# Software-pipelining the forward transform: the H transform, group statistics and spectrum copies of image n interleaved with the W transform of image n+1

A Trainium2 kernel in raw Bass, reviewed for correctness before it was run.

## The reference

~~~python
import numpy as np
import jax
import jax.numpy as jnp
def _softmax(x, axis=-1):
    return jax.nn.softmax(x, axis=axis)
def _gelu(x):
    return jax.nn.gelu(x, approximate=True)
def _silu(x):
    return jax.nn.silu(x)
def _sigmoid(x):
    return jax.nn.sigmoid(x)
def _layernorm(x, axis=-1, eps=1e-5):
    m = jnp.mean(x, axis=axis, keepdims=True)
    v = jnp.var(x, axis=axis, keepdims=True)
    return (x - m) / jnp.sqrt(v + eps)
def _scatter_add(tgt, idx, src, axis=0):
    return tgt.at[idx].add(src)
def _segment_sum(src, seg, n):
    return jax.ops.segment_sum(src, seg, n)
kernel_name = 'mk_conv_preact_d1_conv_nhwc64_7823ad'
def setup_inputs(seed: int = 0):
    np.random.seed(seed)
    _w = jnp.asarray
    def _rec_inputs():
        import jax
        import jax.numpy as jnp
        _gk = jax.random.key(seed)
        x = -0.000125 + 0.9999 * jax.random.normal(jax.random.fold_in(_gk, 1), (8, 256, 256, 64), jnp.float32)
        return x
    x = _rec_inputs()
    def _L0_conv_setup():
        import jax, jax.numpy as jnp
        import numpy as np
        N, R, IN_DIM, OUT_DIM, MODE = (8, 256, 64, 64, 32)
        key = jax.random.key(seed)
        k_x, k_w0, k_w1, k_rw, k_rb = jax.random.split(key, 5)
        scale = 1.0 / (IN_DIM * OUT_DIM) * np.sqrt(IN_DIM + OUT_DIM)
        return {'x': jax.random.normal(k_x, (N, R, R, IN_DIM), dtype=jnp.float32), 'w0': jax.random.normal(k_w0, (MODE, MODE, IN_DIM, OUT_DIM, 2), dtype=jnp.float32) * scale, 'w1': jax.random.normal(k_w1, (MODE, MODE, IN_DIM, OUT_DIM, 2), dtype=jnp.float32) * scale, 'res_w': jax.random.normal(k_rw, (IN_DIM, OUT_DIM), dtype=jnp.float32) * 0.05, 'res_b': jax.random.normal(k_rb, (OUT_DIM,), dtype=jnp.float32) * 0.05}
    _L0_conv_all = _L0_conv_setup()
    _L0_conv_in = {k: v for k, v in _L0_conv_all.items() if k in ('w0', 'w1', 'res_w', 'res_b', )}
    del _L0_conv_all
    return {
        "x": x,
        "L0_conv_w0": _L0_conv_in["w0"],
        "L0_conv_w1": _L0_conv_in["w1"],
        "L0_conv_res_w": _L0_conv_in["res_w"],
        "L0_conv_res_b": _L0_conv_in["res_b"],
    }
def reference(x, L0_conv_w0, L0_conv_w1, L0_conv_res_w, L0_conv_res_b):
    import jax
    import jax.numpy as jnp
    def _L0_conv_ref(x, w0, w1, res_w, res_b):
        import jax, jax.numpy as jnp
        import numpy as np
        N, R, IN_DIM, OUT_DIM, MODE = (8, 256, 64, 64, 32)
        n, r, _, in_dim = x.shape
        m = w0.shape[0]
        rc = r // 2 + 1
        out_dim = w0.shape[3]
        res = jnp.einsum('nhwi,io->nhwo', x, res_w) + res_b
        xt = jnp.transpose(x, (0, 3, 1, 2))
        x_ft = jnp.fft.rfft2(xt, s=(r, r), norm='ortho')
        blk0 = x_ft[:, :, :m, :m]
        blk1 = x_ft[:, :, r - m:, :m]
        W0 = w0[..., 0] + 1j * w0[..., 1]
        W1 = w1[..., 0] + 1j * w1[..., 1]
        out0 = jnp.einsum('nixy,xyio->noxy', blk0, W0)
        out1 = jnp.einsum('nixy,xyio->noxy', blk1, W1)
        out_ft = jnp.zeros((n, out_dim, r, rc), dtype=out0.dtype)
        out_ft = out_ft.at[:, :, :m, :m].set(out0)
        out_ft = out_ft.at[:, :, r - m:, :m].set(out1)
        y = jnp.fft.irfft2(out_ft, s=(r, r), norm='ortho')
        y = jnp.transpose(y, (0, 2, 3, 1))
        return jax.nn.silu(y + res)
    def _gn(v, G=32, eps=1e-5):
        B_, H_, W_, C_ = v.shape
        g = v.reshape(B_, H_, W_, G, C_ // G)
        m = jnp.mean(g, axis=(1, 2, 4), keepdims=True)
        s = jnp.var(g, axis=(1, 2, 4), keepdims=True)
        return ((g - m) / jnp.sqrt(s + eps)).reshape(v.shape)
    def _ln_c(v, eps=1e-6):
        m = jnp.mean(v, axis=-1, keepdims=True)
        s = jnp.var(v, axis=-1, keepdims=True)
        return (v - m) / jnp.sqrt(s + eps)
    def _ln_t(v, eps=1e-5):
        m = jnp.mean(v, axis=-1, keepdims=True)
        s = jnp.var(v, axis=-1, keepdims=True)
        return (v - m) / jnp.sqrt(s + eps)
    def _to_tokens(v):
        B_, H_, W_, C_ = v.shape
        return v.reshape(B_, H_ * W_, C_)
    def _from_tokens(t, like):
        return t.reshape(like.shape)
    x = x + _L0_conv_ref(_gn(x), L0_conv_w0, L0_conv_w1, L0_conv_res_w, L0_conv_res_b)
    return x
_drawn_inputs = setup_inputs
def setup_inputs(seed=0):
    import zlib
    import numpy as np
    out = dict(_drawn_inputs(seed))
    spreads = {}
    factors = {'L0_conv_w0': 8.0, 'L0_conv_w1': 8.0}
    for name, (base, spread) in spreads.items():
        noise = np.random.default_rng([zlib.crc32(name.encode()), seed]).standard_normal(out[name].shape)
        drawn = base * np.exp(spread * noise) if base else spread * noise
        out[name] = jnp.asarray(drawn.astype(out[name].dtype))
    for name, factor in factors.items():
        out[name] = (out[name] * factor).astype(out[name].dtype)
    return out
~~~

## The kernel before

This version passed the check below.

~~~python
from contextlib import ExitStack
import numpy as np
import concourse.bass as bass
from concourse import mybir
N, R, C, MODE = 8, 256, 64, 32
P = 128
KW, KH = MODE, 2 * MODE
KP = KW // 2
GROUPS, EPS = 32, 1e-5
CHUNK = 16
CHUNKS = R // CHUNK
HALF = CHUNK // 2
ROW = 2 * C
CELL = CHUNK * ROW
XSLOTS = 8
BANK = 512
STATROWS = 64
MACROS = R // STATROWS
PER_MACRO = STATROWS // CHUNK
FILLS = C // 4
GK = KW // 4
AFILLS = C // 4
UNITS = R // HALF
OSLOTS = 4
T_FW, T_GH, T_EH, T_EW, T_ID, T_MASK = 0, 128, 640, 1152, 1408, 1536
T_ALL = 1568
E_SCALE, H_SCALE = 2.0 ** 20, 2.0 ** 8
TINY = 2.0 ** -60
POWER_BITS = 0x7F800000
def constant_table():
    t = np.zeros((P, T_ALL))
    w = 2 * np.arange(P)[:, None] + np.arange(2)[None, :]
    kw = np.arange(KW)
    a = 2 * np.pi * w[:, :, None] * kw / R
    t[:, T_FW:T_GH] = (np.stack([np.cos(a), -np.sin(a)], 2) / R).reshape(P, -1)
    kh = np.concatenate([np.arange(MODE), np.arange(R - MODE, R)])
    q = np.arange(P)
    h = (q // HALF)[:, None] * CHUNK + np.arange(2)[None, :] * HALF + (q % HALF)[:, None]
    b = 2 * np.pi * ((h[:, :, None] * kh) % R) / R
    g = np.stack([np.stack([np.cos(b), -np.sin(b)], 2), np.stack([np.sin(b), np.cos(b)], 2)], 2)
    t[:, T_GH:T_EH] = g.reshape(P, -1)
    d = 2 * np.pi * ((kh[:, None] * np.arange(R)) % R) / R
    e = np.stack([np.stack([np.cos(d), np.sin(d)], 1), np.stack([-np.sin(d), np.cos(d)], 1)], 0)
    t[:, T_EH:T_EW] = e.reshape(P, -1)
    order = np.array([GK * tt + gk for gk in range(GK) for tt in range(4)])
    f = 2 * np.pi * order[:, None, None] * w.T[None] / R
    s = np.where(order == 0, 1.0, 2.0)[:, None, None] / R
    ew = np.concatenate([s * np.cos(f), -s * np.sin(f)] * 2, 0)
    t[:, T_EW:T_ID] = E_SCALE * ew.reshape(P, -1)
    t[:, T_ID:T_MASK] = np.eye(P)
    t[:, T_MASK:] = (q[:, None] % C) // (C // GROUPS) == np.arange(GROUPS)
    return t.astype(np.float32)
def spectral_layer(nc, x, w0, w1, res_w, res_b, table, out):
    fp32, fp16, int32 = mybir.dt.float32, mybir.dt.float16, mybir.dt.int32
    ALU = mybir.AluOpType
    ACT = mybir.ActivationFunctionType
    AX = mybir.AxisListType
    ds = bass.ds
    x_rows = x.rearrange("n h (p two) c -> p (n h) (two c)", two=2)
    out_rows = out.rearrange("n h (p two) c -> p (n h) (two c)", two=2)
    w0_rows = w0.rearrange("x (q two) i o r -> (two i) x q (o r)", two=2)
    w1_rows = w1.rearrange("x (q two) i o r -> (two i) x q (o r)", two=2)
    mixed = nc.dram_tensor("mixed_modes", [KH, P, 4 * C], fp32).ap()
    mixed_in = mixed.rearrange("k p f -> p k f")
    peaks_dram = nc.dram_tensor("peaks", [P, 1], fp32).ap()
    mixed_out = mixed.rearrange("k (g n r) f -> n r k g f", g=GK, n=N)
    with ExitStack() as ctx:
        def sb(name, shape, dtype=fp32):
            return ctx.enter_context(nc.sbuf_tensor(name, shape, dtype))
        def sem(name):
            return ctx.enter_context(nc.semaphore(name))
        ring = sb("ring", [P, XSLOTS, CELL])
        work = sb("work", [P, 2, C * P])
        spectrum = sb("spectrum", [P, KH, KP, N, 2])
        const = sb("const", [P, T_ALL])
        ones = sb("ones", [P, P])
        w_block = sb("w_block", [P, P])
        w_scaled = sb("w_scaled", [P, P])
        cells = sb("cells", [P, MACROS, GROUPS, 6])
        spread = sb("spread", [P, MACROS, GROUPS, 2])
        sums = sb("sums", [P, GROUPS])
        mean = sb("mean", [P, GROUPS])
        rstd = sb("rstd", [P, GROUPS])
        var = sb("var", [P, GROUPS])
        root = sb("root", [P, GROUPS])
        picked = sb("picked", [P, GROUPS])
        chan = sb("chan", [P, 4])
        scale_all = sb("scale_all", [P, N])
        shift_all = sb("shift_all", [P, N])
        dc_all = sb("dc_all", [P, N])
        ew = sb("ew", [P, 2, 2, P], fp16)
        bias = sb("bias", [1, 2 * C])
        span = sb("span", [P, 8])
        spare = sb("spare", [P, 4])
        psum = ctx.enter_context(nc.psum_tensor("psum", [P, 8, BANK], fp32))
        fw = const[:, T_FW:T_GH].rearrange("p (two m) -> p two m", two=2)
        gh = const[:, T_GH:T_EH].rearrange("p (a r m) -> p a r m", a=2, r=2)
        eh = const[:, T_EH:T_EW].rearrange("p (r h) -> p r h", r=2)
        ew_full = const[:, T_EW:T_ID].rearrange("p (two m) -> p two m", two=2)
        ident = const[:, T_ID:T_MASK]
        mask = const[:, T_MASK:T_ALL]
        x_slot = [ring[:, s, :].rearrange("p (h f) -> p h f", f=ROW) for s in range(XSLOTS)]
        w_slot = [ring[:, s, :].rearrange("p (q o r) -> p q o r", q=KP, r=2) for s in range(XSLOTS)]
        rows_w = work[:, 0, :].rearrange("p (c h) -> p c h", c=C)
        rows_h = work[:, 1, :].rearrange("p (m c) -> p m c", c=C)
        blocks = work[:, 0, 0:4 * KP * 2 * 2 * N * 2].rearrange(
            "p (b q v k n r) -> p b q v k n r", b=4, q=KP, v=2, k=2, n=N)
        mix_out = work[:, 1, 0:4 * 2 * 4 * C].rearrange("p (m k f) -> p m k f", m=4, k=2)
        o_slot = [work[:, 0, s * CELL:(s + 1) * CELL].rearrange("p (h f) -> p h f", f=ROW) for s in range(OSLOTS)]
        flat = spectrum[:, :, :, :, :].rearrange("p a b c d -> p (a b c d)")
        rows_back = flat[:, 0:R * C // 2].bitcast(fp16).rearrange("p (h o) -> p h o", o=C)
        at = R * C // 2
        modes = flat[:, at:at + KW * C].rearrange("p (k o) -> p k o", o=C)
        at += KW * C
        xt = [flat[:, at + b * 2 * BANK:at + (b + 1) * 2 * BANK] for b in range(2)]
        at += 4 * BANK
        peaks = flat[:, at:at + P]
        correction = flat[0:1, at + P:at + P + N * C].rearrange("p (n o) -> p n o", o=C)
        S_PEAK, S_TOP, S_INV, S_POW, S_H, S_Z, S_UNZ, S_NOW = range(8)
        consts_loaded = sem("consts_loaded")
        w_cleared = sem("w_cleared")
        res_loaded = sem("res_loaded")
        ones_set = sem("ones_set")
        x1_loaded = [sem(f"x1_loaded{s}") for s in range(XSLOTS)]
        fw_done = sem("fw_done")
        rows_w_copied = sem("rows_w_copied")
        turned = sem("turned")
        rows_h_copied = sem("rows_h_copied")
        fh_done = sem("fh_done")
        spectrum_copied = sem("spectrum_copied")
        stats_done = sem("stats_done")
        dve_step = sem("dve_step")
        sums_ready = sem("sums_ready")
        totals_ready = sem("totals_ready")
        totals_read = sem("totals_read")
        var_ready = sem("var_ready")
        root_ready = sem("root_ready")
        chan_ready = sem("chan_ready")
        blocks_cleared = sem("blocks_cleared")
        w_loaded = [sem(f"w_loaded{s}") for s in range(XSLOTS)]
        blocks_ready = sem("blocks_ready")
        mix_done = sem("mix_done")
        mix_banks = sem("mix_banks")
        mixed_stored = [sem(f"mixed_stored{m}") for m in range(4)]
        modes_loaded = sem("modes_loaded")
        shifts_summed = sem("shifts_summed")
        correction_ready = sem("correction_ready")
        peak_ready = sem("peak_ready")
        peak_stored = sem("peak_stored")
        peaks_loaded = sem("peaks_loaded")
        scale_ready = sem("scale_ready")
        weights_ready = sem("weights_ready")
        prep_step = sem("prep_step")
        ih_done = sem("ih_done")
        hi_copied = sem("hi_copied")
        lo_copied = sem("lo_copied")
        x2_loaded = [sem(f"x2_loaded{s}") for s in range(OSLOTS)]
        xt_done = sem("xt_done")
        xt_banks = sem("xt_banks")
        z_done = sem("z_done")
        z_banks = sem("z_banks")
        added = sem("added")
        stored = [sem(f"stored{s}") for s in range(OSLOTS)]
        block = ctx.enter_context(nc.Block())
        @block.sync
        def _(sp):
            sp.dma_start(const[:, :], table).then_inc(consts_loaded, 16)
            for s in range(4):
                for free in (stored[s], mixed_stored[s]):
                    sp.dma_start(spare[0:1, 2:3], table[0:1, 0:1]).then_inc(free, 16)
                    sp.wait_ge(free, 16)
            sp.wait_ge(w_cleared, 1)
            for b in range(2):
                sp.dma_start(w_block[b * C:(b + 1) * C, b * C:(b + 1) * C], res_w).then_inc(res_loaded, 16)
            sp.dma_start(bias[0:1, 0:C], res_b.rearrange("(a o) -> a o", a=1)).then_inc(res_loaded, 16)
            def load_x(s, row, loaded):
                for part in range(2):
                    sp.dma_start(x_slot[s][:, HALF * part:HALF * (part + 1), :],
                                 x_rows[:, ds(row + HALF * part, HALF), :]).then_inc(loaded[s], 16)
            for s in range(XSLOTS):
                load_x(s, s * CHUNK, x1_loaded)
            def refill(n, macro):
                chunks = sp.snap(CHUNKS * n + PER_MACRO * (macro + 1))
                sp.wait_ge(stats_done, chunks)
                sp.wait_ge(fw_done, chunks)
                for j in range(PER_MACRO):
                    s = (macro % 2) * PER_MACRO + j
                    load_x(s, R * n + STATROWS * (macro + 2) + CHUNK * j, x1_loaded)
            with sp.Fori(0, N - 1) as n:
                for macro in range(MACROS):
                    refill(n, macro)
            for macro in range(MACROS - 2):
                refill(N - 1, macro)
            def load_weights(s, it):
                rows = w0_rows if s < 4 else w1_rows
                for part in range(2):
                    sp.dma_start(ring[:, s, part * CELL // 2:(part + 1) * CELL // 2].rearrange(
                                     "p (a q f) -> p a q f", a=1, f=2 * C),
                                 rows[:, ds(4 * it + s % 4, 1), part * KP // 2:(part + 1) * KP // 2, :]
                                 ).then_inc(w_loaded[s], 16)
            for macro in range(2):
                sp.wait_ge(stats_done, CHUNKS * (N - 1) + PER_MACRO * (MACROS - 1 + macro))
                sp.wait_ge(fw_done, CHUNKS * (N - 1) + PER_MACRO * (MACROS - 1 + macro))
                for s in range(4 * macro, 4 * macro + 4):
                    load_weights(s, 0)
            with sp.Fori(0, 7) as it:
                for s in range(XSLOTS):
                    sp.wait_ge(mix_done, 4 + 8 * it + s + 1)
                    load_weights(s, it + 1)
            for s in range(OSLOTS):
                sp.wait_ge(mix_done, 4 + KH - 8 + s + 1)
                load_x(s, s * CHUNK, x2_loaded)
            with sp.Fori(0, N * CHUNKS // OSLOTS - 1) as four:
                for s in range(OSLOTS):
                    sp.wait_ge(added, OSLOTS * four + s + 1)
                    load_x(s, CHUNK * (OSLOTS * four + s + OSLOTS), x2_loaded)
                    sp.dma_start(out_rows[:, ds(CHUNK * (OSLOTS * four + s), CHUNK), :], o_slot[s]
                                 ).then_inc(stored[s], 16)
            last = N * CHUNKS - OSLOTS
            for s in range(OSLOTS):
                sp.wait_ge(added, last + s + 1)
                sp.dma_start(out_rows[:, CHUNK * (last + s):CHUNK * (last + s + 1), :], o_slot[s]
                             ).then_inc(stored[s], 16)
            for s in range(OSLOTS):
                sp.wait_ge(stored[s], 16 * (N * CHUNKS // OSLOTS + 1))
        @block.gpsimd
        def _(pool):
            pool.memset(w_block[:, :], 0.0).then_inc(w_cleared, 1)
            pool.memset(ones[:, :], 1.0).then_inc(ones_set, 1)
            for m in range(4):
                pool.wait_ge(mixed_stored[m], 16 * 9)
            def load_modes(n):
                for ri in range(2):
                    pool.dma_start(modes[ri * KH:(ri + 1) * KH].rearrange("p (g t) o -> p g (t o)", t=4),
                                   mixed_out[n, ri]).then_inc(modes_loaded, 16)
            load_modes(0)
            with pool.Fori(0, N - 1) as n:
                pool.wait_ge(ih_done, AFILLS * (n + 1))
                load_modes(n + 1)
        @block.scalar
        def _(act):
            act.wait_ge(consts_loaded, 16)
            nc.scalar.copy(spare[:, 0:1], const[:, 0:1]).then_inc(mix_banks, 4)
            nc.scalar.copy(spare[:, 1:2], const[:, 0:1]).then_inc(z_banks, 2)
            with act.Fori(0, N) as n:
                for k in range(CHUNKS):
                    act.wait_ge(fw_done, CHUNKS * n + k + 1)
                    nc.scalar.copy(rows_w[:, :, HALF * k:HALF * (k + 1)],
                                   psum[:, k % 2, :].rearrange("p (h c) -> p c h", c=C)).then_inc(rows_w_copied, 1)
                for f in range(FILLS):
                    act.wait_ge(turned, FILLS * n + f + 1)
                    nc.scalar.copy(rows_h[:, :, 4 * f:4 * f + 4],
                                   psum[:, 2 + f % 2, :].rearrange("p (c m) -> p m c", c=4)).then_inc(rows_h_copied, 1)
                act.wait_ge(var_ready, n + 1)
                nc.scalar.activation(root[:, :], var[:, :], ACT.Sqrt).then_inc(root_ready, 1)
                act.wait_ge(fh_done, 4 * (n + 1))
                act.wait_ge(chan_ready, n + 1)
                for b in range(4):
                    nc.scalar.activation(spectrum[:, :, 4 * b:4 * b + 4, n, :].rearrange("p k q r -> p q r k"),
                                         psum[:, 4 + b, :].rearrange("p (q r k) -> p q r k", q=4, r=2),
                                         ACT.Identity, scale=chan[:, 0:1]).then_inc(spectrum_copied, 1)
            def mix_copy(it, m):
                act.wait_ge(mix_done, 4 + 8 * it + 2 * m + 2)
                act.wait_ge(mixed_stored[m], 16 * (it + 1))
                nc.scalar.copy(mix_out[:, m, :, :], psum[:, m, :].rearrange("p (k f) -> p k f", k=2)
                               ).then_inc(mix_banks, 1)
                act.wait_ge(mix_banks, 4 + 4 * it + m + 1)
                kh = 4 * it + 2 * m if m < 2 else 4 * it + MODE + 2 * (m - 2)
                act.dma_start(mixed_in[:, ds(kh, 2), :], mix_out[:, m, :, :]).then_inc(mixed_stored[m], 16)
            with act.Fori(0, 8) as it:
                for m in range(4):
                    mix_copy(it, m)
            def silu(n, it, v):
                unit = UNITS * n + 8 * it + v
                s = v // 2
                if v % 2 == 0:
                    act.wait_ge(stored[s], 16 * (4 * n + it + 1))
                act.wait_ge(z_done, unit + 1)
                bank = 2 * (v % 2)
                nc.scalar.activation(
                    o_slot[s][:, HALF * (v % 2):HALF * (v % 2 + 1), :],
                    psum[:, bank:bank + 2, :].rearrange("p b (h f) -> p (b h) f", f=ROW),
                    ACT.Silu, scale=span[:, S_NOW:S_NOW + 1]).then_inc(z_banks, 1)
            def copy_hi(n):
                for f in range(AFILLS):
                    act.wait_ge(ih_done, AFILLS * n + f + 1)
                    for half in range(2):
                        rows = slice(C * half, C * (half + 1))
                        o = 32 * half + 2 * f
                        ins = nc.scalar.activation(rows_back[rows, :, o:o + 2],
                                                   psum[rows, f % 4, :].rearrange("p (o h) -> p h o", o=2),
                                                   ACT.Identity, scale=span[rows, S_H:S_H + 1])
                    ins.then_inc(hi_copied, 1)
            def store_peak(n):
                act.wait_ge(peak_ready, n + 1)
                act.dma_start(peaks_dram, span[:, S_PEAK:S_PEAK + 1]).then_inc(peak_stored, 16)
            def load_peaks(n):
                act.wait_ge(peak_stored, 16 * (n + 1))
                act.dma_start(peaks, peaks_dram.rearrange("p a -> (p a)").partition_broadcast(P)
                              ).then_inc(peaks_loaded, 16)
            def silus(n, it, ahead=False):
                for v in range(8):
                    silu(n, it, v)
                    if ahead and v == 2:
                        store_peak(n + 1)
                    if ahead and v == 3:
                        load_peaks(n + 1)
            def begin(n):
                act.wait_ge(scale_ready, n + 1)
                copy_hi(n)
                act.wait_ge(weights_ready, n + 1)
            store_peak(0)
            load_peaks(0)
            begin(0)
            with act.Fori(0, N - 1) as n:
                with act.Fori(0, 3) as it:
                    silus(n, it)
                silus(n, 3, ahead=True)
                begin(n + 1)
            with act.Fori(0, 4) as it:
                silus(N - 1, it)
        @block.vector
        def _(dve):
            dve.wait_ge(res_loaded, 48)
            nc.vector.tensor_scalar(bias[0:1, 0:C], bias[0:1, 0:C], float(R), None, ALU.mult).then_inc(xt_banks, 2)
            dve.wait_ge(consts_loaded, 16)
            nc.vector.tensor_copy(ew[:, 0, :, :], ew_full).then_inc(prep_step, 1)
            dve.wait_ge(prep_step, 1)
            nc.vector.tensor_tensor(ew[:, 1, :, :], ew_full, ew[:, 0, :, :], ALU.subtract).then_inc(prep_step, 1)
            steps = [0]
            STEPS = 14
            def step(n, ins):
                steps[0] += 1
                ins.then_inc(dve_step, 1)
                dve.wait_ge(dve_step, STEPS * n + steps[0])
            means = cells[:, :, :, 1:5:3]
            moments = cells[:, :, :, 2:6:3]
            with dve.Fori(0, N) as n:
                for macro in range(MACROS):
                    for j in range(PER_MACRO):
                        dve.wait_ge(x1_loaded[(macro % 2) * PER_MACRO + j], 32 * (2 * n + macro // 2 + 1))
                    s = (macro % 2) * PER_MACRO
                    rows = ring[:, s:s + PER_MACRO, :].rearrange("p s (h two c) -> p (s h) two c", two=2, c=C)
                    for g in range(GROUPS):
                        ins = nc.vector.bn_stats(cells[:, macro, g, :], rows[:, :, :, 2 * g:2 * g + 2])
                    ins.then_inc(stats_done, PER_MACRO)
                dve.wait_ge(stats_done, CHUNKS * (n + 1))
                nc.vector.tensor_reduce(sums[:, :], means.rearrange("p m g s -> p g m s"), AX.XY, ALU.add
                                        ).then_inc(sums_ready, 1)
                dve.wait_ge(totals_ready, 2 * n + 1)
                step(n, nc.vector.tensor_scalar(mean[:, :], psum[:, 2, 0:GROUPS],
                                                1.0 / (P * MACROS * 2), None, ALU.mult))
                step(n, nc.vector.tensor_tensor(
                    spread[:, :, :, :], means,
                    mean[:, :].rearrange("p (a g b) -> p a g b", a=1, b=1).to_broadcast([P, MACROS, GROUPS, 2]),
                    ALU.subtract))
                step(n, nc.vector.tensor_tensor(spread[:, :, :, :], spread[:, :, :, :], spread[:, :, :, :], ALU.mult))
                step(n, nc.vector.scalar_tensor_tensor(spread[:, :, :, :], spread[:, :, :, :],
                                                       float(STATROWS * 2), moments, ALU.mult, ALU.add))
                nc.vector.tensor_reduce(sums[:, :], spread[:, :, :, :].rearrange("p m g s -> p g m s"), AX.XY, ALU.add
                                        ).then_inc(sums_ready, 1)
                dve.wait_ge(totals_ready, 2 * n + 2)
                nc.vector.tensor_scalar(var[:, :], psum[:, 3, 0:GROUPS], 1.0 / (R * R * (C // GROUPS)), EPS,
                                        ALU.mult, ALU.add).then_inc(var_ready, 1)
                dve.wait_ge(root_ready, n + 1)
                step(n, nc.vector.reciprocal(rstd[:, :], root[:, :]))
                step(n, nc.vector.tensor_tensor(root[:, :], rstd[:, :], rstd[:, :], ALU.mult))
                step(n, nc.vector.tensor_tensor(root[:, :], root[:, :], var[:, :], ALU.mult))
                step(n, nc.vector.tensor_scalar(root[:, :], root[:, :], -0.5, 1.5, ALU.mult, ALU.add))
                step(n, nc.vector.tensor_tensor(rstd[:, :], rstd[:, :], root[:, :], ALU.mult))
                step(n, nc.vector.tensor_tensor(picked[:, :], rstd[:, :], mask, ALU.mult))
                step(n, nc.vector.tensor_reduce(chan[:, 0:1], picked[:, :], AX.X, ALU.add))
                step(n, nc.vector.tensor_tensor(picked[:, :], mean[:, :], mask, ALU.mult))
                step(n, nc.vector.tensor_reduce(chan[:, 1:2], picked[:, :], AX.X, ALU.add))
                step(n, nc.vector.tensor_tensor(chan[:, 2:3], chan[:, 0:1], chan[:, 1:2], ALU.mult))
                nc.vector.tensor_scalar(scale_all[:, ds(n, 1)], chan[:, 0:1], 1.0, None, ALU.mult)
                nc.vector.tensor_scalar(shift_all[:, ds(n, 1)], chan[:, 2:3], 1.0, None, ALU.mult)
                nc.vector.tensor_scalar(dc_all[:, ds(n, 1)], chan[:, 2:3], -float(R), None, ALU.mult
                                        ).then_inc(chan_ready, 1)
                assert steps[0] == STEPS
            dve.wait_ge(fh_done, 4 * N)
            dve.wait_ge(rows_h_copied, FILLS * N)
            nc.vector.memset(blocks.rearrange("p b q v k n r -> p (b q v k n r)"), 0.0).then_inc(blocks_cleared, 1)
            dve.wait_ge(spectrum_copied, 4 * N)
            nc.vector.tensor_tensor(spectrum[0:C, 0, 0, :, 0], spectrum[0:C, 0, 0, :, 0], dc_all[0:C, :], ALU.add
                                    ).then_inc(blocks_cleared, 1)
            dve.wait_ge(blocks_cleared, 2)
            with dve.Fori(0, 8) as it:
                for s in range(8):
                    dve.wait_ge(mix_done, 8 * it + s + 1)
                    kh = 4 * it + s if s < 4 else 4 * it + MODE + s - 4
                    for half in range(2):
                        rows = slice(C * half, C * (half + 1))
                        z = spectrum[rows, kh, :, :, :]
                        b = blocks[rows, s % 4, :, :, half, :, :]
                        nc.vector.tensor_scalar(b[:, :, 0], z, 1.0, None, ALU.mult)
                        nc.vector.tensor_scalar(b[:, :, 1, :, 0], z[:, :, :, 1], -1.0, None, ALU.mult)
                        ins = nc.vector.tensor_scalar(b[:, :, 1, :, 1], z[:, :, :, 0], 1.0, None, ALU.mult)
                    ins.then_inc(blocks_ready, 1)
            def xt_copy(n, it, v):
                dve.wait_ge(xt_done, UNITS * n + 8 * it + v + 1)
                nc.vector.tensor_copy(xt[v % 2].rearrange("p (b f) -> p b f", b=2),
                                      psum[:, 4 + 2 * (v % 2):6 + 2 * (v % 2), :]).then_inc(xt_banks, 1)
            def add_x(n, it, v):
                dve.wait_ge(z_banks, UNITS * n + 8 * it + v + 3)
                rows = slice(HALF * (v % 2), HALF * (v % 2 + 1))
                s = v // 2
                ins = nc.vector.tensor_tensor(o_slot[s][:, rows, :], o_slot[s][:, rows, :], x_slot[s][:, rows, :],
                                              ALU.add)
                if v % 2:
                    ins.then_inc(added, 1)
            def units(n, it, last=False, ahead=False):
                for v in range(8):
                    if not (last and v == 7):
                        xt_copy(n, it, v + 1) if v < 7 else xt_copy(n, it + 1, 0)
                    if ahead and v == 1:
                        find_peak(n + 1)
                    if ahead and v == 5:
                        find_scale(n + 1)
                    add_x(n, it, v)
            PREP = 8
            prepared = [0]
            def prep(n, ins):
                prepared[0] += 1
                ins.then_inc(prep_step, 1)
                dve.wait_ge(prep_step, 2 + PREP * n + prepared[0])
            def col(k):
                return span[:, k:k + 1]
            def find_peak(n):
                prepared[0] = 0
                prep(n, nc.vector.tensor_scalar(bias[0:1, C:2 * C].rearrange("p (a o) -> p a o", a=1),
                                                correction[:, ds(n, 1), :], 1.0, None, ALU.mult))
                dve.wait_ge(modes_loaded, 32 * (n + 1))
                prep(n, nc.vector.tensor_tensor(modes[0:1, 0, :], modes[0:1, 0, :], bias[0:1, C:2 * C], ALU.add))
                nc.vector.tensor_reduce(col(S_PEAK), modes.rearrange("p k o -> p (k o)"), AX.X, ALU.max,
                                        apply_absolute_value=True).then_inc(peak_ready, 1)
            def find_scale(n):
                dve.wait_ge(peaks_loaded, 16 * (n + 1))
                prep(n, nc.vector.tensor_reduce(col(S_TOP), peaks, AX.X, ALU.max))
                prep(n, nc.vector.tensor_scalar(col(S_TOP), col(S_TOP), TINY, None, ALU.max))
                prep(n, nc.vector.reciprocal(col(S_INV), col(S_TOP)))
                prep(n, nc.vector.tensor_scalar(col(S_POW).bitcast(int32), col(S_INV).bitcast(int32), POWER_BITS, None,
                                                ALU.bitwise_and))
                prep(n, nc.vector.tensor_scalar(col(S_Z), col(S_POW), H_SCALE * E_SCALE, None, ALU.mult))
                prep(n, nc.vector.reciprocal(col(S_UNZ), col(S_Z)))
                nc.vector.tensor_scalar(col(S_H), col(S_POW), H_SCALE, None, ALU.mult).then_inc(scale_ready, 1)
                assert prepared[0] == PREP
            def begin(n):
                xt_copy(n, 0, 0)
                nc.vector.tensor_scalar(col(S_NOW), col(S_UNZ), 1.0, None, ALU.mult)
                nc.vector.tensor_scalar(chan[:, 0:1], scale_all[:, ds(n, 1)], 1.0, None, ALU.mult
                                        ).then_inc(dve_step, 1)
                dve.wait_ge(dve_step, STEPS * N + 2 * n + 1)
                nc.vector.tensor_scalar(chan[:, 1:2], chan[:, 0:1], col(S_Z), None, ALU.mult).then_inc(dve_step, 1)
                dve.wait_ge(dve_step, STEPS * N + 2 * n + 2)
                nc.vector.tensor_scalar(w_scaled[:, :], w_block[:, :], chan[:, 1:2], None, ALU.mult
                                        ).then_inc(weights_ready, 1)
                dve.wait_ge(scale_ready, n + 1)
                for f in range(AFILLS):
                    dve.wait_ge(hi_copied, AFILLS * n + f + 1)
                    for half in range(2):
                        rows = slice(C * half, C * (half + 1))
                        other = slice(C * (1 - half), C * (2 - half))
                        o = 32 * half + 2 * f
                        ins = nc.vector.scalar_tensor_tensor(
                            rows_back[other, :, o:o + 2], psum[rows, f % 4, :].rearrange("p (o h) -> p h o", o=2),
                            span[rows, S_H:S_H + 1], rows_back[rows, :, o:o + 2], ALU.mult, ALU.subtract)
                    ins.then_inc(lo_copied, 1)
            dve.wait_ge(shifts_summed, N)
            nc.vector.scalar_tensor_tensor(
                correction, psum[0:1, 4, :].rearrange("p (n o) -> p n o", o=C), -float(R),
                bias[0:1, 0:C].rearrange("p (a o) -> p a o", a=1).to_broadcast([1, N, C]), ALU.mult, ALU.add
            ).then_inc(correction_ready, 1)
            dve.wait_ge(correction_ready, 1)
            find_peak(0)
            find_scale(0)
            begin(0)
            with dve.Fori(0, N - 1) as n:
                with dve.Fori(0, 3) as it:
                    units(n, it)
                units(n, 3, last=True, ahead=True)
                begin(n + 1)
            with dve.Fori(0, 3) as it:
                units(N - 1, it)
            units(N - 1, 3, last=True)
        @block.tensor
        def _(pe):
            pe.wait_ge(consts_loaded, 16)
            pe.wait_ge(ones_set, 1)
            nc.tensor.matmul(psum[:, 0, 0:P], ones[:, :], ones[:, :], start=True, stop=True).then_inc(mix_done, 4)
            def total(n, which):
                pe.wait_ge(sums_ready, 2 * n + which + 1)
                nc.tensor.matmul(psum[:, 2 + which, 0:GROUPS], ones[:, :], sums[:, :], start=True, stop=True
                                 ).then_inc(totals_ready, 1)
            with pe.Fori(0, N) as n:
                for k in range(CHUNKS):
                    if k >= 2:
                        pe.wait_ge(rows_w_copied, CHUNKS * n + k - 1)
                    pe.wait_ge(x1_loaded[k % XSLOTS], 32 * (2 * n + k // XSLOTS + 1))
                    for two in range(2):
                        for half in range(2):
                            ins = nc.tensor.matmul(
                                psum[half * C:(half + 1) * C, k % 2, :], fw[:, two, :],
                                x_slot[k % XSLOTS][:, HALF * half:HALF * (half + 1), two * C:(two + 1) * C],
                                start=two == 0, stop=two == 1)
                    ins.then_inc(fw_done, 1)
                pe.wait_ge(rows_w_copied, CHUNKS * (n + 1))
                for f in range(FILLS):
                    if f >= 2:
                        pe.wait_ge(rows_h_copied, FILLS * n + f - 1)
                    for c in range(4):
                        ins = nc.tensor.transpose(psum[:, 2 + f % 2, c * P:(c + 1) * P], rows_w[:, 4 * f + c, :], ident)
                    ins.then_inc(turned, 1)
                pe.wait_ge(rows_h_copied, FILLS * (n + 1))
                for q in range(KP):
                    for half in range(2):
                        for ri in range(2):
                            for odd in range(2):
                                m = half * 2 * KW + ri * KW + 2 * q + odd
                                ins = nc.tensor.matmul(psum[odd * C:(odd + 1) * C, 4 + q // 4, (q % 4) * P:(q % 4 + 1) * P],
                                                       rows_h[:, m, :], gh[:, half, ri, :],
                                                       start=(half, ri) == (0, 0), stop=(half, ri) == (1, 1))
                    if q % 4 == 3:
                        ins.then_inc(fh_done, 1)
                    if q in (0, 4):
                        total(n, q // 4)
            pe.wait_ge(chan_ready, N)
            pe.wait_ge(spectrum_copied, 4 * N)
            for n in range(N):
                nc.tensor.matmul(psum[0:1, 4, n * C:(n + 1) * C], shift_all[:, n:n + 1], w_block[:, 0:C],
                                 start=True, stop=True).then_inc(shifts_summed, 1)
            with pe.Fori(0, 8) as it:
                for s in range(8):
                    pe.wait_ge(blocks_ready, 8 * it + s + 1)
                    pe.wait_ge(w_loaded[s], 32 * (it + 1))
                    if s % 2 == 0:
                        pe.wait_ge(mix_banks, 4 * it + s // 2 + 1)
                    for t in range(4):
                        for v in range(2):
                            for g in range(4):
                                ins = nc.tensor.matmul(
                                    psum[32 * g:32 * (g + 1), s // 2, (4 * (s % 2) + t) * C:(4 * (s % 2) + t + 1) * C],
                                    blocks[:, s % 4, 4 * t + g, v, :, :, :].rearrange("p k n r -> p (k n r)"), w_slot[s][:, 4 * t + g, :, v],
                                    start=v == 0, stop=v == 1)
                    ins.then_inc(mix_done, 1)
            def transpose_x(n, it, v):
                s = v // 2
                if v % 2 == 0:
                    pe.wait_ge(x2_loaded[s], 32 * (4 * n + it + 1))
                pe.wait_ge(xt_banks, UNITS * n + 8 * it + v + 1)
                for row in range(HALF):
                    ins = nc.tensor.transpose(psum[:, 4 + 2 * (v % 2) + row // 4, (row % 4) * P:(row % 4 + 1) * P],
                                              x_slot[s][:, HALF * (v % 2) + row, :], ident)
                ins.then_inc(xt_done, 1)
            def sum_unit(n, it, v):
                pe.wait_ge(xt_banks, UNITS * n + 8 * it + v + 3)
                pe.wait_ge(z_banks, UNITS * n + 8 * it + v + 1)
                if v == 0:
                    pe.wait_ge(weights_ready, n + 1)
                    pe.wait_ge(hi_copied, AFILLS * (n + 1))
                    pe.wait_ge(lo_copied, AFILLS * (n + 1))
                for four in range(2):
                    row = HALF * (8 * it + v) + 4 * four
                    z = psum[:, 2 * (v % 2) + four, :].rearrange("p (h two o) -> p h two o", two=2, o=C)
                    for two in range(2):
                        for part in range(2):
                            nc.tensor.matmul(z[:, :, two, :], ew[:, part, two, :], rows_back[:, ds(row, 4), :],
                                             start=(two, part) == (0, 0), stop=False, skip_group_check=True)
                    for h in range(4):
                        c0 = (4 * four + h) * P
                        ins = nc.tensor.matmul(z[:, h, :, :], xt[v % 2][:, c0:c0 + P], w_scaled[:, :],
                                               start=False, stop=h == 3, skip_group_check=True)
                ins.then_inc(z_done, 1)
            def units(n, it, last):
                for v in range(8):
                    if not (last and v == 7):
                        transpose_x(n, it, v + 1) if v < 7 else transpose_x(n, it + 1, 0)
                    sum_unit(n, it, v)
            pe.wait_ge(mix_banks, 4 + 4 * 8)
            pe.wait_ge(correction_ready, 1)
            pe.wait_ge(prep_step, 2)
            with pe.Fori(0, N) as n:
                transpose_x(n, 0, 0)
                pe.wait_ge(peak_ready, n + 1)
                pe.wait_ge(z_banks, UNITS * n + 2)
                for f in range(AFILLS):
                    if f >= 4:
                        pe.wait_ge(hi_copied, AFILLS * n + f - 3)
                        pe.wait_ge(lo_copied, AFILLS * n + f - 3)
                    for o in range(2):
                        for half in range(2):
                            for ri in range(2):
                                tile = 2 * half + ri
                                ins = nc.tensor.matmul(psum[32 * tile:32 * (tile + 1), f % 4, o * R:(o + 1) * R],
                                                       modes[:, :, 32 * half + 2 * f + o], eh[:, ri, :],
                                                       start=True, stop=True)
                    ins.then_inc(ih_done, 1)
                with pe.Fori(0, 3) as it:
                    units(n, it, False)
                units(n, 3, True)
def kernel(x, L0_conv_w0, L0_conv_w1, L0_conv_res_w, L0_conv_res_b):
    import concourse.bacc as bacc
    from concourse.bass_utils import run_bass_kernel_spmd
    nc = bacc.Bacc("TRN2", target_bir_lowering=False, num_devices=1)
    arrays, args = {}, []
    for name, a in (("x", x), ("w0", L0_conv_w0), ("w1", L0_conv_w1), ("res_w", L0_conv_res_w),
                    ("res_b", L0_conv_res_b), ("table", constant_table())):
        a = np.ascontiguousarray(a)
        arrays[name] = a
        args.append(nc.dram_tensor(name, a.shape, mybir.dt.from_np(a.dtype), kind="ExternalInput").ap())
    out = nc.dram_tensor("out", (N, R, R, C), mybir.dt.float32, kind="ExternalOutput").ap()
    spectral_layer(nc, *args, out)
    return run_bass_kernel_spmd(nc, [arrays], core_ids=[0]).results[0]["out"]
~~~

## The change

The forward phase used to finish one image on all engines before it began the next. The new version peels image 0, then runs seven trips in which the tensor engine alternates `along_w(n + 1, k)` with `along_h(n, k)`. The scalar engine fits the square root and the four spectrum copies of image n between row copies of image n+1, at the places named by `ROOT_AT` and `SPECTRUM_AT`. The vector engine splits the statistics into `head` and `tail`, with the first `measure` of the next image between them, so the loads and the other engines keep moving; the last image is drained after the loop.

~~~diff
--- before.py
+++ after.py
@@ -21,8 +21,9 @@
 GK = KW // 4
 AFILLS = C // 4
 UNITS = R // HALF
 OSLOTS = 4
+ROOT_AT, SPECTRUM_AT = 9, (11, 12, 13, 15)
 T_FW, T_GH, T_EH, T_EW, T_ID, T_MASK = 0, 128, 640, 1152, 1408, 1536
 T_ALL = 1568
 E_SCALE, H_SCALE = 2.0 ** 20, 2.0 ** 8
 TINY = 2.0 ** -60
@@ -241,25 +242,40 @@
         def _(act):
             act.wait_ge(consts_loaded, 16)
             nc.scalar.copy(spare[:, 0:1], const[:, 0:1]).then_inc(mix_banks, 4)
             nc.scalar.copy(spare[:, 1:2], const[:, 0:1]).then_inc(z_banks, 2)
-            with act.Fori(0, N) as n:
-                for k in range(CHUNKS):
-                    act.wait_ge(fw_done, CHUNKS * n + k + 1)
-                    nc.scalar.copy(rows_w[:, :, HALF * k:HALF * (k + 1)],
-                                   psum[:, k % 2, :].rearrange("p (h c) -> p c h", c=C)).then_inc(rows_w_copied, 1)
+            def copy_rows_w(n, k):
+                act.wait_ge(fw_done, CHUNKS * n + k + 1)
+                nc.scalar.copy(rows_w[:, :, HALF * k:HALF * (k + 1)],
+                               psum[:, k % 2, :].rearrange("p (h c) -> p c h", c=C)).then_inc(rows_w_copied, 1)
+            def copy_rows_h(n):
                 for f in range(FILLS):
                     act.wait_ge(turned, FILLS * n + f + 1)
                     nc.scalar.copy(rows_h[:, :, 4 * f:4 * f + 4],
                                    psum[:, 2 + f % 2, :].rearrange("p (c m) -> p m c", c=4)).then_inc(rows_h_copied, 1)
+            def take_root(n):
                 act.wait_ge(var_ready, n + 1)
                 nc.scalar.activation(root[:, :], var[:, :], ACT.Sqrt).then_inc(root_ready, 1)
-                act.wait_ge(fh_done, 4 * (n + 1))
+            def copy_spectrum(n, b):
+                act.wait_ge(fh_done, 4 * n + b + 1)
                 act.wait_ge(chan_ready, n + 1)
-                for b in range(4):
-                    nc.scalar.activation(spectrum[:, :, 4 * b:4 * b + 4, n, :].rearrange("p k q r -> p q r k"),
-                                         psum[:, 4 + b, :].rearrange("p (q r k) -> p q r k", q=4, r=2),
-                                         ACT.Identity, scale=chan[:, 0:1]).then_inc(spectrum_copied, 1)
+                nc.scalar.activation(spectrum[:, :, 4 * b:4 * b + 4, ds(n, 1), :].rearrange("p k q n r -> p q (n r) k"),
+                                     psum[:, 4 + b, :].rearrange("p (q r k) -> p q r k", q=4, r=2),
+                                     ACT.Identity, scale=chan[:, 0:1]).then_inc(spectrum_copied, 1)
+            for k in range(CHUNKS):
+                copy_rows_w(0, k)
+            copy_rows_h(0)
+            with act.Fori(0, N - 1) as n:
+                for k in range(CHUNKS):
+                    copy_rows_w(n + 1, k)
+                    if k == ROOT_AT:
+                        take_root(n)
+                    if k in SPECTRUM_AT:
+                        copy_spectrum(n, SPECTRUM_AT.index(k))
+                copy_rows_h(n + 1)
+            take_root(N - 1)
+            for b in range(4):
+                copy_spectrum(N - 1, b)
             def mix_copy(it, m):
                 act.wait_ge(mix_done, 4 + 8 * it + 2 * m + 2)
                 act.wait_ge(mixed_stored[m], 16 * (it + 1))
                 nc.scalar.copy(mix_out[:, m, :, :], psum[:, m, :].rearrange("p (k f) -> p k f", k=2)
@@ -334,17 +350,18 @@
                 ins.then_inc(dve_step, 1)
                 dve.wait_ge(dve_step, STEPS * n + steps[0])
             means = cells[:, :, :, 1:5:3]
             moments = cells[:, :, :, 2:6:3]
-            with dve.Fori(0, N) as n:
-                for macro in range(MACROS):
-                    for j in range(PER_MACRO):
-                        dve.wait_ge(x1_loaded[(macro % 2) * PER_MACRO + j], 32 * (2 * n + macro // 2 + 1))
-                    s = (macro % 2) * PER_MACRO
-                    rows = ring[:, s:s + PER_MACRO, :].rearrange("p s (h two c) -> p (s h) two c", two=2, c=C)
-                    for g in range(GROUPS):
-                        ins = nc.vector.bn_stats(cells[:, macro, g, :], rows[:, :, :, 2 * g:2 * g + 2])
-                    ins.then_inc(stats_done, PER_MACRO)
+            def measure(n, macro):
+                for j in range(PER_MACRO):
+                    dve.wait_ge(x1_loaded[(macro % 2) * PER_MACRO + j], 32 * (2 * n + macro // 2 + 1))
+                s = (macro % 2) * PER_MACRO
+                rows = ring[:, s:s + PER_MACRO, :].rearrange("p s (h two c) -> p (s h) two c", two=2, c=C)
+                for g in range(GROUPS):
+                    ins = nc.vector.bn_stats(cells[:, macro, g, :], rows[:, :, :, 2 * g:2 * g + 2])
+                ins.then_inc(stats_done, PER_MACRO)
+            def head(n):
+                steps[0] = 0
                 dve.wait_ge(stats_done, CHUNKS * (n + 1))
                 nc.vector.tensor_reduce(sums[:, :], means.rearrange("p m g s -> p g m s"), AX.XY, ALU.add
                                         ).then_inc(sums_ready, 1)
                 dve.wait_ge(totals_ready, 2 * n + 1)
@@ -358,8 +375,9 @@
                 step(n, nc.vector.scalar_tensor_tensor(spread[:, :, :, :], spread[:, :, :, :],
                                                        float(STATROWS * 2), moments, ALU.mult, ALU.add))
                 nc.vector.tensor_reduce(sums[:, :], spread[:, :, :, :].rearrange("p m g s -> p g m s"), AX.XY, ALU.add
                                         ).then_inc(sums_ready, 1)
+            def tail(n):
                 dve.wait_ge(totals_ready, 2 * n + 2)
                 nc.vector.tensor_scalar(var[:, :], psum[:, 3, 0:GROUPS], 1.0 / (R * R * (C // GROUPS)), EPS,
                                         ALU.mult, ALU.add).then_inc(var_ready, 1)
                 dve.wait_ge(root_ready, n + 1)
@@ -377,8 +395,18 @@
                 nc.vector.tensor_scalar(shift_all[:, ds(n, 1)], chan[:, 2:3], 1.0, None, ALU.mult)
                 nc.vector.tensor_scalar(dc_all[:, ds(n, 1)], chan[:, 2:3], -float(R), None, ALU.mult
                                         ).then_inc(chan_ready, 1)
                 assert steps[0] == STEPS
+            for macro in range(MACROS):
+                measure(0, macro)
+            with dve.Fori(0, N - 1) as n:
+                head(n)
+                measure(n + 1, 0)
+                tail(n)
+                for macro in range(1, MACROS):
+                    measure(n + 1, macro)
+            head(N - 1)
+            tail(N - 1)
             dve.wait_ge(fh_done, 4 * N)
             dve.wait_ge(rows_h_copied, FILLS * N)
             nc.vector.memset(blocks.rearrange("p b q v k n r -> p (b q v k n r)"), 0.0).then_inc(blocks_cleared, 1)
             dve.wait_ge(spectrum_copied, 4 * N)
@@ -491,40 +519,52 @@
             def total(n, which):
                 pe.wait_ge(sums_ready, 2 * n + which + 1)
                 nc.tensor.matmul(psum[:, 2 + which, 0:GROUPS], ones[:, :], sums[:, :], start=True, stop=True
                                  ).then_inc(totals_ready, 1)
-            with pe.Fori(0, N) as n:
-                for k in range(CHUNKS):
-                    if k >= 2:
-                        pe.wait_ge(rows_w_copied, CHUNKS * n + k - 1)
-                    pe.wait_ge(x1_loaded[k % XSLOTS], 32 * (2 * n + k // XSLOTS + 1))
-                    for two in range(2):
-                        for half in range(2):
-                            ins = nc.tensor.matmul(
-                                psum[half * C:(half + 1) * C, k % 2, :], fw[:, two, :],
-                                x_slot[k % XSLOTS][:, HALF * half:HALF * (half + 1), two * C:(two + 1) * C],
-                                start=two == 0, stop=two == 1)
-                    ins.then_inc(fw_done, 1)
+            def along_w(n, k):
+                if k >= 2:
+                    pe.wait_ge(rows_w_copied, CHUNKS * n + k - 1)
+                pe.wait_ge(x1_loaded[k % XSLOTS], 32 * (2 * n + k // XSLOTS + 1))
+                for two in range(2):
+                    for half in range(2):
+                        ins = nc.tensor.matmul(
+                            psum[half * C:(half + 1) * C, k % 2, :], fw[:, two, :],
+                            x_slot[k % XSLOTS][:, HALF * half:HALF * (half + 1), two * C:(two + 1) * C],
+                            start=two == 0, stop=two == 1)
+                ins.then_inc(fw_done, 1)
+            def turn(n):
                 pe.wait_ge(rows_w_copied, CHUNKS * (n + 1))
                 for f in range(FILLS):
                     if f >= 2:
                         pe.wait_ge(rows_h_copied, FILLS * n + f - 1)
                     for c in range(4):
                         ins = nc.tensor.transpose(psum[:, 2 + f % 2, c * P:(c + 1) * P], rows_w[:, 4 * f + c, :], ident)
                     ins.then_inc(turned, 1)
-                pe.wait_ge(rows_h_copied, FILLS * (n + 1))
-                for q in range(KP):
-                    for half in range(2):
-                        for ri in range(2):
-                            for odd in range(2):
-                                m = half * 2 * KW + ri * KW + 2 * q + odd
-                                ins = nc.tensor.matmul(psum[odd * C:(odd + 1) * C, 4 + q // 4, (q % 4) * P:(q % 4 + 1) * P],
-                                                       rows_h[:, m, :], gh[:, half, ri, :],
-                                                       start=(half, ri) == (0, 0), stop=(half, ri) == (1, 1))
-                    if q % 4 == 3:
-                        ins.then_inc(fh_done, 1)
-                    if q in (0, 4):
-                        total(n, q // 4)
+            def along_h(n, q):
+                if q == 0:
+                    pe.wait_ge(rows_h_copied, FILLS * (n + 1))
+                for half in range(2):
+                    for ri in range(2):
+                        for odd in range(2):
+                            m = half * 2 * KW + ri * KW + 2 * q + odd
+                            ins = nc.tensor.matmul(psum[odd * C:(odd + 1) * C, 4 + q // 4, (q % 4) * P:(q % 4 + 1) * P],
+                                                   rows_h[:, m, :], gh[:, half, ri, :],
+                                                   start=(half, ri) == (0, 0), stop=(half, ri) == (1, 1))
+                if q % 4 == 3:
+                    ins.then_inc(fh_done, 1)
+                if q in (1, 3):
+                    total(n, q // 2)
+            for k in range(CHUNKS):
+                along_w(0, k)
+            turn(0)
+            with pe.Fori(0, N - 1) as n:
+                for k in range(CHUNKS):
+                    along_w(n + 1, k)
+                    along_h(n, k)
+                pe.wait_ge(chan_ready, n + 1)
+                turn(n + 1)
+            for q in range(KP):
+                along_h(N - 1, q)
             pe.wait_ge(chan_ready, N)
             pe.wait_ge(spectrum_copied, 4 * N)
             for n in range(N):
                 nc.tensor.matmul(psum[0:1, 4, n * C:(n + 1) * C], shift_all[:, n:n + 1], w_block[:, 0:C],
~~~

## The check

The check is the build for the chip, then a run in the instruction-level simulator with its race detector on. The run must end, and the outputs must be finite and agree with the reference within bounds. The ways it can end:

A. it passes
B. a data race: two accesses to the same memory (SBUF, PSUM or DRAM) that nothing orders, a PSUM bank conflict among them
C. a semaphore race: a wait that different increments can meet, or an increment or clear that is not ordered with a wait and can change what the wait sees
D. deadlock or hang: instructions wait on each other for ever, whether the build finds the cycle, the simulator stops, or the run times out
E. NaN or inf turns up in an output or on the way
F. wrong values: finite, but they differ from the reference by more than the check allows
G. a read of memory that was never written or still holds another tile's data, or an access out of bounds
H. the build refuses the kernel: no space, an operand or instruction that the hardware rules do not allow, or a check of the builder such as low-precision accumulation
I. the chip stops the program with an error

## The review, before the run

**Deadlock, the largest risk of a reorder.** In trip n the scalar engine blocks at k=9 on `var_ready` n+1.
- That needs `total(n, 1)`, issued after `along_h(n, 3)`, and both reductions in `head(n)`. `head(n)` needs only `stats_done` 16(n+1) and `total(n, 0)`, issued after q=1.
- `measure(n+1, 0)` stands before `tail(n)`. Its loads come from `refill(n, 2)`, which needs both counts at 16n+12; those are already met.
- `along_w(n+1, 8..11)` needs `refill(n+1, 0)`, hence `stats_done` 16(n+1)+4, which `measure(n+1, 0)` supplies before `tail(n)`.
- `along_w(n+1, 12..15)` needs `measure(n+1, 1)`, which follows `tail(n)`. `tail(n)` waits for the root at k=9, and 9 < 12, so no cycle forms.
- Spectrum copies at k=11, 12, 13 and 15 need `along_h` q=3, 7, 11 and 15. The tensor engine reaches `along_w(n+1, 15)` once row copy 13 is done. It then issues `along_h(n, 15)` without needing the scalar engine again.
- `turn(n+1)` waits for `chan_ready` n+1 and for 16(n+2) row copies. All arrive before `copy_rows_h(n+1)`.

**PSUM banks.**
- Banks 0/1: from k=2 on, `rows_w_copied` ≥ 16(n+1)+k-1 guards reuse. k=0 and 1 are covered by the full wait at the head of `turn(n)`.
- Banks 2/3: `along_h(n, 0)` waits for all `rows_h_copied` of image n, so the totals land after the scalar engine's reads. The new `pe.wait_ge(chan_ready, n + 1)` keeps `turn(n+1)` behind the vector reads of both totals.
- Banks 4..7: `copy_spectrum(n, b)` waits `fh_done` ≥ 4n+b+1, and image n never returns to that bank. For image n+1, `along_h(n+1, 0)` waits for `rows_h_copied` 16(n+2). Those copies follow all four spectrum copies in scalar program order, the ordering the old version also relied on.
- Each accumulation group of `along_w` and `along_h` closes before the other begins, and they use different banks.

**SBUF reuse.**
- `rows_w`: copy (n+1, 0) waits for `fw_done` from a matmul issued after `turn(n)`.
- `rows_h`: it is rewritten only after `turned` of n+1, which follows every `along_h(n, q)`.
- `cells`: `measure(n+1, 0)` overwrites macro 0. The first `means` reduction is closed by `totals_ready`. The subtraction and the `moments` read are closed by `step` waits. The last reduction in `head` reads only `spread`.
- `sums`, `spread`: `totals_ready` 2n+1 and 2n+2 close their readers.
- `chan`: `tail(n+1)` writes after `root_ready` n+2. That root is taken in the next trip, or after the loop for the last image, after `copy_spectrum(n, 3)`.
- `var` and `root` keep the `var_ready`/`root_ready` handshake.
- Ring slots: refills wait on both `stats_done` and `fw_done`, unchanged. No later load of a slot can satisfy an earlier wait on its semaphore.

**Counts.** `head` has 4 steps and `tail` 10, which is 14 = `STEPS`; `steps[0] = 0` is reset in each `head`. Over 1+7 images, `fw_done` and `rows_w_copied` reach 128. `fh_done` and `spectrum_copied` reach 32, `chan_ready` 8. Except for `rows_w_copied`, these are the values later phases wait for.

**Shapes.** `ds(n, 1)` keeps a size-1 axis of step 2; `(n r)` merges it with r (count 2, step 1). The result is [128, 4, 2, 64], matching the PSUM view. `ds` with a register and with an integer is already used on `scale_all`.

**Numerics.** The same operations run on the same data, and all eight spectrum slices are written. The blocks memset still waits for 4N and 16N.

**Least trust.** The reuse of banks 4..7 is ordered through `rows_h_copied` and scalar program order, not through `spectrum_copied`. With the copies now spread through the trip this still holds, because `SPECTRUM_AT` ends at 15, before `copy_rows_h(n + 1)`.

A 89%, B 4%, C 1%, D 2%, E 0.5%, F 1%, G 0.5%, H 1.5%, I 0.5%

Forecast: A.

## The result

The version passed the check.

## Which parts matter

Each of these was run through the same check:

- the change without its part at lines 495 to 526 (from `with pe.Fori(0, N) as n:`) of the kernel before: passed the check

## Why

The change is a reordering on three engines. The riskiest places are the cross-engine waits inside one trip and the memory that image n+1 takes over from image n.

**Root against loads.** In the vector code, `measure(n + 1, 0)` stands before `tail(n)`, and `tail(n)` waits `dve.wait_ge(root_ready, n + 1)`. The scalar engine gives that root only after `copy_rows_w(n + 1, 9)`. That copy needs `along_w(n + 1, 9)`, which needs slot 1 refilled by `refill(n + 1, 0)`. The refill waits for `stats_done` at 16(n+1)+4, which `measure(n + 1, 0)` supplies, and for the same count of `fw_done`, reached after `along_w(n + 1, 3)`. So the chain closes before `tail(n)` is needed.
- Were the measure placed after `tail(n)`, the chain would return to itself (not run).
- With `ROOT_AT` at 12, row copy 12 would need `measure(n + 1, 1)`, which follows `tail(n)`. That is also a cycle (not run).

**Spectrum places.** After row copy k, the scalar engine has made k+1 copies of image n+1. By `pe.wait_ge(rows_w_copied, CHUNKS * n + k - 1)`, the tensor engine can then go as far as step k+2. Bank b needs q = 4b+3, so k must be at least 4b+1: 1, 5, 9, 13. The places 11, 12, 13, 15 satisfy this and follow `ROOT_AT`. Putting bank 3 at 12 would stall both engines, and a place before 9 would wait for `chan_ready` ahead of the root it depends on (neither run).

**Banks 4 to 7.** Nothing on the tensor engine waits for `spectrum_copied` inside the loop. The order is indirect: `along_h(n + 1, 0)` waits for `rows_h_copied` at 16(n+2), and those copies stand after all four spectrum copies in scalar order.

**Banks 2 and 3.** The vector engine reads the totals in `head(n)` and `tail(n)` before `chan_ready` n+1. At least two things keep `turn(n + 1)` behind them. One is the new `pe.wait_ge(chan_ready, n + 1)`. The other is that `turn(n + 1)` waits for all sixteen row copies, while row copies 12 to 15 stand after `copy_spectrum(n, 0)`, which itself waits for `chan_ready` n+1.

**The run with the old tensor loop.** That run kept the new scalar and vector order, had no per-trip `chan_ready` wait in the tensor code, and passed. It fits the second ordering being enough, and it shows that the scalar and vector reorder does not depend on the tensor interleave. There, `along_h` of image n is issued before `along_w` of the next, so its results stand earlier in tensor order than in the interleave.

**SBUF.** `copy_rows_h(n)` waits for every `turned` of image n before the scalar engine overwrites `rows_w`. `copy_spectrum(n, 3)` waits for `fh_done` at 4n+4 before `rows_h` is overwritten. `chan` is rewritten after `root_ready` n+2, which comes after the last spectrum copy of image n in scalar order. `cells` of macro 0 is overwritten only after the `step` waits in `head(n)`, and the last reduction there reads only `spread`.

**Counts.** `head` makes 4 steps and `tail` 10, equal to `STEPS`, and `steps[0] = 0` resets the count each time. Forgetting the reset would trip `assert steps[0] == STEPS` in the second traced `tail` (not run).

The evidence does not show the new tensor order without its `chan_ready` wait, nor the scalar or vector part left out alone, nor any time gained.

## On a chip

The pass leaves open the time gained and behaviour under real engine timing. The Trainium skill's PSUM page says two engines overlapping in one bank and quadrant raise an error on the chip, and the code's semaphores and program order, as traced above, keep such pairs apart. No chip run is shown.

## The review in hindsight

The forecast was right. The deciding step was the deadlock trace, which carried the waits through the loads and reached "the root at k=9, and 9 < 12, so no cycle forms". The review also named the indirect ordering of banks 4 to 7 and found the scalar order that closes it.

Two reasons were right, but the code gives a second one for each. The review credits `pe.wait_ge(chan_ready, n + 1)` with holding `turn(n+1)` off banks 2 and 3. The same order already follows from `rows_w_copied` and the `chan_ready` wait in `copy_spectrum`, and the run with the old tensor loop passed without that wait. For `rows_w`, it argued from a later matmul, which holds because the tensor engine's matmuls complete in order. A more direct reason is that the scalar engine has itself waited for all `turned` counts in `copy_rows_h(n)`.

"No later load of a slot can satisfy an earlier wait" was asserted rather than counted. It holds because each refill waits for both consumers of the slot's previous load.

## What to carry to other kernels

When a loop is software-pipelined across engines, follow each new wait back through the loads and buffer refills, with numbers, until it reaches work that stands earlier in every engine's program. Where a buffer is reused without a direct semaphore, look for an order through another count and the reader's program order, and check that the moved reads still stand before that count. An explicit wait may repeat an order that already exists: here a version with the old tensor loop, which lacks it, passed too.
